# A change to a kernel

A Trainium2 kernel in raw Bass. Each change is traced through the code before it is run; then its result is given, and at the end why.

## The inputs

From the reference program:

~~~python
kernel_name = 'mk_gnn_resnorm_d2_gnn_r32_2594b8'
~~~

The reference program's inputs, by name, type and shape:

~~~text
x: float32 [3125, 16]
src: int32 [103125]
dst: int32 [103125]
edge_attr_13: float32 [103125, 13]
L0_gnn_W1: float32 [16, 16]
L0_gnn_b1: float32 [16]
L0_gnn_W2: float32 [16, 16]
L0_gnn_b2: float32 [16]
L1_gnn_fnet_w1: float32 [13, 32]
L1_gnn_fnet_b1: float32 [32]
L1_gnn_fnet_w2: float32 [32, 256]
L1_gnn_fnet_b2: float32 [256]
L1_gnn_gru_w_ih: float32 [48, 16]
L1_gnn_gru_w_hh: float32 [48, 16]
L1_gnn_gru_b_ih: float32 [48]
L1_gnn_gru_b_hh: float32 [48]
~~~

## The kernel

This version passes the check below. Parts that the changes do not touch are left out, as marked.

~~~python
import concourse.bass as bass
from concourse import mybir
from contextlib import ExitStack
NODES, FEAT, EDGES, EDGE_FEAT, HIDDEN = 3125, 16, 103125, 13, 32
P = 125
NT = NODES // P
TILES = EDGES // P
CH = 11
CHUNKS = TILES // CH
POOL_T = (0, 5, 5, 6, 6)
PE_MAX = CH - min(POOL_T[1:])
POOL_MAX = max(POOL_T)
KEYS, LOWS = 2, 13
HELD = KEYS * LOWS
ROWS = -(-NODES // HELD)
EC = PE_MAX * P
WIN = 8
SLOTS = CH * WIN
SPAN = 64
BLK = 456
BLOCKS = 7
ACCW = BLK * BLOCKS
BASE, TURN = 32, 64
GATES = 3 * FEAT
CW = CH * HIDDEN
XW = CH * WIN * FEAT
QUADS = 17
MLP_T = 6
MLP_ROWS = 1 + MLP_T * EDGE_FEAT
DEG, GCN1, GCN2, GRU1, GRU2 = range(5)
def gnn_kernel(nc, x_in, src_in, src_flat, keys_in, dst_in, first_in, edge_t, w1_in, b1_in, gw1_in, gb1_in, gw2_in, gb2_in,
               w2_in, b2_in, wih_t, whh_t, bih_in, bhh_in, ident_in, iota_in, slot_in, out):
# ... lines 33 to 36 left out
    with ctx:
        def sb(name, shape, dt=f32):
            return ctx.enter_context(nc.sbuf_tensor(name, shape, dt))
        def sem(name):
            return ctx.enter_context(nc.semaphore(name))
# ... lines 42 to 44 left out
        hidden = sb("hidden", [P, TILES * HIDDEN])
        slot_node = sb("slot_node", [SLOTS, CHUNKS])
        ident = sb("ident", [P, P])
        iota = sb("iota", [P, BLK])
        ones = sb("ones", [P, P])
        ones_half = sb("ones_half", [P, FEAT], bf16)
        w2q = sb("w2q", [128, 4, FEAT])
        b2m = sb("b2m", [FEAT, FEAT])
        w2row = sb("w2row", [HIDDEN, FEAT * FEAT])
        gw = [sb("gw1", [FEAT, FEAT]), sb("gw2", [FEAT, FEAT])]
# ... lines 55 to 61 stand in the diff
        low_hot = sb("low_hot", [P, CHUNKS * PE_MAX, LOWS], bf16)
        idx = [sb(f"idx{s}", [P, POOL_MAX], i32) for s in range(4)]
        xsrc = [sb(f"xsrc{s}", [P, CH, FEAT]) for s in range(4)]
        key_row = [sb(f"key_row{s}", [ROWS, EC], f16) for s in range(4)]
        key_hot = [sb(f"key_hot{s}", [ROWS, KEYS * EC + 128 - P], bf16) for s in range(2)]
# ... lines 67 to 70 left out
        slots_sb = [sb(f"slots_sb{s}", [SLOTS, FEAT]) for s in range(2)]
        place = [sb(f"place{s}", [SLOTS, SPAN]) for s in range(2)]
        first_i, first_f, slot_matrix = (hidden[0:CH + 1, (7 + k) * TILES:(7 + k) * TILES + w]
                                         for k, w in enumerate((CHUNKS, CHUNKS, SLOTS)))
        first_i = first_i[0:CH, :].bitcast(i32)
# ... lines 76 to 82 stand in the diff
        wide = scratch[:, 0:ACCW]
        gate_i, gate_h, gate_n = (scratch[:, k * NT * GATES:(k + 1) * NT * GATES]
                                  .rearrange("p (t g) -> p t g", g=GATES) for k in range(3))
        rows = sb("rows", [TURN + FEAT, ACCW])
        acc = rows[0:FEAT, :]
        table_t = rows[TURN:TURN + FEAT, 0:NODES]
        first_dst = rows[BASE:BASE + 1, 0:TILES].bitcast(i32)
        b2row = rows[BASE:BASE + 1, TILES:TILES + FEAT * FEAT]
        x0 = sb("x0", [P, NT, FEAT])
        x1 = sb("x1", [P, NT, FEAT])
        table = sb("table", [P, NT, FEAT])
        parts = sb("parts", [ROWS, 3, HELD * FEAT], bf16)
        picked = sb("picked", [P, PE_MAX * LOWS, FEAT])
        held, left = (picked[0:ROWS, k * HELD:(k + 1) * HELD, :].rearrange("p t f -> p (t f)") for k in range(2))
        y = sb("y", [P, NT, FEAT])
        z = picked[:, 2 * HELD:2 * HELD + NT, :]
        dinv = sb("dinv", [P, NT, 1])
        inv_deg = sb("inv_deg", [P, NT, 1])
        stat = sb("stat", [P, NT, 1])
        var = sb("var", [P, NT, 1])
# ... lines 103 to 107 left out
        g_hidden = hidden_ring[1][:, 0:HIDDEN]
        g_hidden_t = hidden_ring[0][0:HIDDEN, 0:P]
        g_prod = picked[:, 0:FEAT, :]
        g_msg = sb("g_msg", [P, FEAT])
        bank = [ctx.enter_context(nc.psum_tensor(f"bank{i}", [128, 512], f32)) for i in range(8)]
        sum_bank, slot_bank, place_bank, pick_bank, mlp_bank = bank[0:2], bank[2], bank[3], bank[4:8], bank[6:8]
        tables = [None] + [nc.dram_tensor(f"table_dram{k}", [NODES, FEAT], f32).ap() for k in range(1, 5)]
# ... lines 115 to 125 left out
        v_step = sem("v_step")
# ... lines 127 to 136 left out
        key_hot_ready = sem("key_hot_ready")
# ... lines 138 to 147 left out
        slotted = sem("slotted")
# ... lines 149 to 164 left out
        g_added = sem("g_added")
        table_ready = sem("table_ready")
        table_stored = sem("table_stored")
        table_turned = sem("table_turned")
        table_t_ready = sem("table_t_ready")
        node_sums = sem("node_sums")
        node_hidden = sem("node_hidden")
        node_free = sem("node_free")
        rz_in = sem("rz_in")
        rz_out = sem("rz_out")
        n_in = sem("n_in")
        n_out = sem("n_out")
        sqrt_in = sem("sqrt_in")
# ... lines 178 to 184 stand in the diff
            for c in range(4):
                step(c, c % 2, c % 4, c // 4 + 1)
            with nc.Fori(0, QUADS, engines=[eng.engine], hint_back_edge=True) as i:
                for k in range(4, 8):
                    step(i * 4 + k, k % 2, k % 4, i + (k // 4 + 1))
            for c in (72, 73, 74):
                step(c, c % 2, c % 4, c // 4 + 1)
        def later(c, n):
# ... lines 193 to 200 stand in the diff
            sp.dma_start(dst_i, dst_in).then_inc(ints_in, 16)
            sp.dma_start(first_i, first_in).then_inc(ints_in, 16)
            sp.dma_start(first_dst, dst_in[0:1, :]).then_inc(ints_in, 16)
            sp.dma_start(src_i[:, :], src_in).then_inc(ints_in, 16)
            sp.dma_start(low_f.bitcast(i32), src_flat).then_inc(ints_in, 16)
            loads = [(ident[:, :], ident_in), (iota[:, :], iota_in), (keys[:, :], keys_in), (slot_matrix, slot_in),
# ... lines 207 to 214 stand in the diff
                      (bih[:, :], bih_in.to_broadcast([P, GATES])), (bhh[:, :], bhh_in.to_broadcast([P, GATES]))]
            assert len(loads) == N_CONSTS + 1
            for to, what in loads:
                sp.dma_start(to, what).then_inc(consts_in, 16)
            sp.wait_ge(w1_zero, 1)
            for j in range(MLP_T):
                at = slice(j * HIDDEN, (j + 1) * HIDDEN)
                sp.dma_start(w1_blocks[1 + j * EDGE_FEAT:1 + (j + 1) * EDGE_FEAT, at], w1_in).then_inc(w1_in_place, 16)
                sp.dma_start(w1_blocks[0:1, at], b1_in).then_inc(w1_in_place, 16)
            sp.wait_ge(keys_made, 1)
            sp.dma_start(keys_dram, key_f16).then_inc(keys_stored, 16)
            sp.wait_ge(keys_stored, 16)
            def load_keys(ph, c, r):
                if later(c, 4):
                    sp.wait_ge(key_hot_ready, c + ((ph - GCN1) * CHUNKS - 3))
                    sp.sem_inc(load_turn, 1)
                w = (CH - POOL_T[ph]) * P
                sp.dma_start(key_row[r][:, 0:w], keys_flat[:, ds(c * (CH * P) + POOL_T[ph] * P, w)].to_broadcast([ROWS, w])
                             ).then_inc(key_row_in[r], 16)
            def load_edges(c, s, r, n):
                if later(c, 4):
                    sp.wait_ge(mlp_done, c - 3)
                    sp.sem_inc(load_turn, 1)
                sp.dma_start(edges_sb[r][1:MLP_ROWS, :], edge_t[:, ds(c * (2 * P), 2 * P)]).then_inc(edges_in[r], 16)
# ... lines 239 to 244 stand in the diff
                sp.wait_ge(table_stored, 16 * k)
                whole = ROWS - 1
                sp.dma_start(held[0:whole, :], tables[k][0:whole * HELD, :].rearrange("(p t) f -> p (t f)", t=HELD)
                             ).then_inc(held_in, 16)
                rest = (NODES - whole * HELD) * FEAT
                sp.dma_start(held[whole:ROWS, 0:rest], tables[k][whole * HELD:NODES, :].rearrange("(o t) f -> o (t f)", o=1)
                             ).then_inc(held_in, 16)
                def step(c, s, r, n):
# ... lines 253 to 261 stand in the diff
            sp.dma_start(out.rearrange("(p t) f -> p t f", t=NT), y[:, :, :]).then_inc(out_stored, 16)
            sp.wait_ge(out_stored, 16)
        @block.gpsimd
        def _(pool):
            pool.wait_ge(flag_ready, 1)
            general = pool.value_load(flag_i[0:1, 0:1], min_val=0, max_val=1)
            for ph in range(GCN1, GRU2 + 1):
                pool.wait_ge(table_stored, 16 * ph)
                with pool.If(general < 1):
# ... lines 271 to 289 left out
                pool.nop()
        @block.scalar
        def _(act):
# ... lines 293 to 295 left out
            general = act.value_load(flag_i[0:1, 0:1], min_val=0, max_val=1)
# ... lines 297 to 299 left out
            def copy_hidden(ph, c, s):
                if later(c, 2):
                    act.wait_ge(summed, c + (ph * CHUNKS - 1))
                nc.scalar.activation(hidden_ring[s][:, :], hidden[:, ds(c * CW, CW)], ACT.Copy).then_inc(hidden_copied, 1)
            def copy_window(ph, c, s):
                if later(c, 2):
                    act.wait_ge(summed, c + (ph * CHUNKS - 1))
                nc.scalar.activation(window[s][:, :].rearrange("p (j n) -> p j n", n=WIN), onehot[:, ds(c * CH, CH), :], ACT.Copy
                                     ).then_inc(window_copied, 1)
            def copy_sums(ph, c, s):
# ... lines 310 to 312 left out
                if ph >= GRU1:
                    nc.scalar.activation(sums_sb[s][:, :], sum_bank[s][:, 0:CW], ACT.Copy)
                nc.scalar.activation(xsum_sb[s][:, :], sum_bank[s][0:FEAT, CW:CW + SLOTS], ACT.Copy).then_inc(xsum_copied, 1)
            def copy_slots(ph, c, s):
                act.wait_ge(slotted, c + (1 + ph * CHUNKS))
                if later(c, 2):
                    act.wait_ge(placed, c + (ph * CHUNKS - 1))
                nc.scalar.activation(slots_sb[s][:, :], slot_bank[0:SLOTS, 0:FEAT], ACT.Copy).then_inc(slots_copied, 1)
            for ph in range(DEG, GRU2 + 1):
# ... lines 322 to 332 stand in the diff
                            copy_window(ph, c, s)
                        if ph >= GRU1:
                            copy_hidden(ph, c, s)
                        copy_sums(ph, c, s)
                        if ph == DEG:
# ... lines 338 to 342 left out
                with act.Else():
                    if ph == DEG:
                        steps(act, relu_hidden)
                    if ph >= GRU1:
                        with act.Fori(0, TILES) as t:
                            act.wait_ge(g_transposed, t + (2 + (ph - GRU1) * TILES))
                            nc.scalar.activation(g_hidden_t, bank[7][0:HIDDEN, 256:256 + P], ACT.Copy).then_inc(g_hidden_ready, 1)
                act.nop()
                if ph >= GRU1:
                    act.wait_ge(rz_in, ph - GRU1 + 1)
                    nc.scalar.activation(gate_i[:, :, 0:32], gate_i[:, :, 0:32], ACT.Sigmoid).then_inc(rz_out, 1)
                    act.wait_ge(n_in, ph - GRU1 + 1)
                    nc.scalar.activation(gate_n[:, :, 0:16], gate_n[:, :, 0:16], ACT.Tanh).then_inc(n_out, 1)
# ... lines 356 to 359 left out
        def _(dve):
            chained = [0]
            def link(ins):
                chained[0] += 1
                ins.then_inc(v_step, 1)
                dve.wait_ge(v_step, chained[0])
            for free in (g_blocks, g_added, g_transposed, g_prod_ready):
# ... lines 367 to 369 left out
            nc.vector.memset(w1_blocks, 0.0).then_inc(w1_zero, 1)
# ... lines 371 to 378 left out
            dve.wait_ge(consts_in, 16 * (N_CONSTS + 1))
            for src, twice in ((low_f.bitcast(i32), key_f), (src_i[:, :], key_p)):
                link(nc.vector.tensor_copy(twice, src))
                link(nc.vector.tensor_scalar(twice, twice, -float(LOWS // 2), 1.0 / LOWS, ALU.add, ALU.mult))
                link(nc.vector.tensor_scalar(twice, twice, 12582912.0, None, ALU.add))
                link(nc.vector.tensor_scalar(twice, twice, -12582912.0, None, ALU.add))
            nc.vector.tensor_copy(key_f16, key_f).then_inc(keys_made, 1)
            link(nc.vector.tensor_copy(low_f, src_i[:, :]))
            link(nc.vector.scalar_tensor_tensor(low_f, key_p, -float(LOWS), low_f, ALU.mult, ALU.add))
            lows = low_f.rearrange("p (c j) -> p c j", j=CH)
            for j in range(PE_MAX):
                at = low_hot[:, :, :].rearrange("p (c j) w -> p c j w", j=PE_MAX)[:, :, j, :]
                of = lows[:, :, CH - PE_MAX + j:CH - PE_MAX + j + 1].to_broadcast([P, CHUNKS, LOWS])
                last = nc.vector.tensor_tensor(at, of, iota[:, 0:LOWS].rearrange("p (o w) -> p o w", o=1)
                                               .to_broadcast([P, CHUNKS, LOWS]), ALU.is_equal)
            link(last)
# ... lines 395 to 398 left out
            for n0, n1, b in ((0, half, 0), (half, TILES, 1)):
                base = bank[b][0:P, 0:n1 - n0]
                nc.vector.tensor_tensor(rel[:, n0:n1], dst_f[:, n0:n1], base, ALU.subtract)
                chunk_base = base.rearrange("p (c j) -> p c j", j=CH)[:, :, 0:1].to_broadcast([P, (n1 - n0) // CH, CH])
                last = nc.vector.tensor_tensor(from_chunk[:, n0:n1].rearrange("p (c j) -> p c j", j=CH),
                                               dst_f[:, n0:n1].rearrange("p (c j) -> p c j", j=CH), chunk_base, ALU.subtract)
            link(last)
            nc.vector.tensor_copy(slot_node[:, :], bank[2][0:SLOTS, 0:CHUNKS])
            nc.vector.tensor_tensor(onehot[:, :, :], rel.rearrange("p (t o) -> p t o", o=1).to_broadcast([P, TILES, WIN]),
                                    iota[:, 0:WIN].rearrange("p (o w) -> p o w", o=1).to_broadcast([P, TILES, WIN]),
# ... lines 409 to 419 left out
            link(nc.vector.tensor_scalar(flag_f[:, :], bank[3][0:1, 0:1], 0.5, None, ALU.is_ge))
            link(nc.vector.tensor_copy(flag_i[:, :], flag_f[:, :]))
            dve.nop().then_inc(flag_ready, 1)
            general = dve.value_load(flag_i[0:1, 0:1], min_val=0, max_val=1)
            def window_first(c):
                return dve.value_load(first_dst[0:1, ds(c * CH, 1)], min_val=0, max_val=NODES - 1)
            def add_placed(ph, c, s, first):
                dve.wait_ge(placed, c + (1 + ph * CHUNKS))
                if later(c, 1):
                    dve.wait_ge(added, c + ph * CHUNKS)
                nodes = acc[:, ds(first, SPAN)]
                nc.vector.tensor_tensor(nodes, nodes, place_bank[0:FEAT, 0:SPAN], ALU.add).then_inc(added, 1)
            def take_idx(ph, c, r, n):
                if later(c, 4):
                    dve.wait_ge(gathered[ph][r], (n - 1) * (16 * POOL_T[ph]))
                nc.vector.tensor_copy(idx[r][:, 0:POOL_T[ph]], src_i[:, ds(c * CH, POOL_T[ph])]).then_inc(idx_ready, 1)
            def make_key_hot(ph, c, s, r, n):
                dve.wait_ge(key_row_in[r], (n + (ph - GCN1) * SLOT_USES[r]) * 16)
                if later(c, 2):
                    dve.wait_ge(pick_done, c + ((ph - GCN1) * CHUNKS - 1))
                w = (CH - POOL_T[ph]) * P
                for a in range(KEYS):
                    last = nc.vector.tensor_scalar(key_hot[s][:, a * EC:a * EC + w], key_row[r][:, 0:w], keys[:, a:a + 1], None, ALU.is_equal)
                last.then_inc(key_hot_ready, 1)
            def pick_low(ph, c, s, r):
                dve.wait_ge(pick_done, c + (1 + (ph - GCN1) * CHUNKS))
                if later(c, 4):
                    dve.wait_ge(summed, c + (ph * CHUNKS - 3))
                if later(c, 1):
                    dve.wait_ge(xsrc_ready, c + (ph - GCN1) * CHUNKS)
                mine = CH - POOL_T[ph]
                for j in range(0, mine, 2):
                    m = min(2, mine - j) * LOWS
                    low = low_hot[:, ds(c * PE_MAX + (PE_MAX - mine + j), m // LOWS), :]
                    last = nc.vector.tensor_tensor(
                        picked[:, j * LOWS:j * LOWS + m, :], pick_bank[j // 2][0:P, 0:m * FEAT].rearrange("p (m f) -> p m f", f=FEAT),
                        low.rearrange("p j (b o) -> p (j b) o", o=1).to_broadcast([P, m, FEAT]), ALU.mult)
                last.then_inc(picked_low, 1)
                dve.wait_ge(picked_low, c + (1 + (ph - GCN1) * CHUNKS))
                nc.vector.tensor_reduce(xsrc[r][:, POOL_T[ph]:CH, :],
                                        picked[:, 0:mine * LOWS, :].rearrange("p (j b) f -> p j f b", b=LOWS),
                                        AX.X, ALU.add).then_inc(xsrc_ready, 1)
            def split_table(ph):
                dve.wait_ge(held_in, 32 * ph)
                link(nc.vector.tensor_copy(parts[:, 0, :], held))
                link(nc.vector.tensor_tensor(left, held, parts[:, 0, :], ALU.subtract))
# ... lines 466 to 473 left out
            def widen(ph, c, s, r, n):
                dve.wait_ge(gathered[ph][r], n * (16 * POOL_T[ph]))
                if ph >= GRU1:
                    dve.wait_ge(xsrc_ready, c + (1 + (ph - GCN1) * CHUNKS))
                    if later(c, 2):
                        dve.wait_ge(summed, c + (ph * CHUNKS - 1))
                    nc.vector.tensor_tensor(
                        xwin[s].rearrange("p (j n i) -> p j n i", n=WIN, i=FEAT),
# ... lines 482 to 487 stand in the diff
                link(nc.vector.tensor_tensor(y[:, :, :], y[:, :, :], stat[:, :, :].to_broadcast([P, NT, FEAT]), ALU.subtract))
                link(nc.vector.tensor_tensor(z[:, :, :], y[:, :, :], y[:, :, :], ALU.mult))
                link(nc.vector.tensor_reduce(var[:, :, :], z[:, :, :], AX.X, ALU.add))
                nc.vector.tensor_scalar(var[:, :, :], var[:, :, :], 1.0 / FEAT, 1e-5, ALU.mult, ALU.add).then_inc(sqrt_in, 1)
                dve.wait_ge(sqrt_out, turn)
# ... lines 493 to 501 stand in the diff
                            make_key_hot(ph, c + 2, s, (r + 2) % 4, n + (r + 2) // 4)
                        if later(c, 3):
                            add_placed(ph, c - 3, 1 - s, window_first(c - 3))
                        if ph > DEG:
                            if within(c, 3):
                                take_idx(ph, c + 3, (r + 3) % 4, n + (r + 3) // 4)
                            widen(ph, c, s, r, n)
                        if later(c, 1):
                            make_place(ph, c - 1, 1 - s)
# ... lines 511 to 526 stand in the diff
                    with dve.Fori(0, TILES) as t:
                        if ph > DEG:
                            dve.wait_ge(g_blocks, t + (1 + ph * TILES))
                            nc.vector.tensor_copy(g_idx[:, :], src_i[:, ds(t, 1)]).then_inc(g_idx_ready, 1)
                        if ph >= GRU1:
                            dve.wait_ge(g_transposed, t + (1 + (ph - GRU1) * TILES))
                            nc.vector.tensor_copy(g_hidden, hidden[:, ds(t * HIDDEN, HIDDEN)]).then_inc(g_hidden_copied, 1)
                        dve.wait_ge(g_blocks, t + (1 + ph * TILES))
                        for b in range(BLOCKS):
                            last = nc.vector.tensor_scalar(wide[:, b * BLK:(b + 1) * BLK], iota[:, :], float(b * BLK),
                                                           dst_f[:, ds(t, 1)], ALU.add, ALU.is_equal)
                        last.then_inc(g_wide_ready, 1)
                        if ph > DEG:
                            dve.wait_ge(g_gathered[ph], t * 16 + 16)
                        if ph >= GRU1:
                            dve.wait_ge(g_weights, t + (1 + (ph - GRU1) * TILES))
                            nc.vector.tensor_tensor(g_prod, bank[7][0:P, 0:FEAT * FEAT].rearrange("p (i o) -> p i o", o=FEAT),
                                                    g_x[:, :].rearrange("p (i o) -> p i o", o=1).to_broadcast([P, FEAT, FEAT]),
                                                    ALU.mult).then_inc(g_prod_ready, 1)
                            dve.wait_ge(g_prod_ready, t + (2 + (ph - GRU1) * TILES))
                            nc.vector.tensor_reduce(g_msg[:, :], g_prod.rearrange("p i o -> p o i"), AX.X, ALU.add).then_inc(g_msg_ready, 1)
                        dve.wait_ge(g_blocks, t + (2 + ph * TILES))
                        dve.wait_ge(g_added, t + (1 + ph * TILES))
                        for b in range(BLOCKS):
                            part = acc[:, b * BLK:(b + 1) * BLK]
# ... lines 552 to 560 stand in the diff
                    nc.vector.tensor_scalar(stat[:, :, :], count, 1.0, None, ALU.max)
                    nc.vector.tensor_scalar(var[:, :, :], count, 1.0, None, ALU.add).then_inc(sqrt_in, 1)
                    dve.wait_ge(sqrt_out, 1)
                    link(nc.vector.reciprocal(dinv[:, :, :], var[:, :, :]))
                    link(nc.vector.reciprocal(inv_deg[:, :, :], stat[:, :, :]))
# ... lines 566 to 579 stand in the diff
                                                ALU.mult).then_inc(table_ready, 1)
                    else:
                        link(nc.vector.tensor_tensor(y[:, :, :], y[:, :, :], x0[:, :, :], ALU.add))
# ... lines 583 to 614 stand in the diff
        @block.tensor
        def _(pe):
            mm = nc.tensor.matmul
            pe.wait_ge(dst_ready, 1)
            pe.wait_ge(consts_in, 16 * (N_CONSTS + 1))
            half = 35 * CH
            mm(bank[0][0:P, 0:half], ones[0:1, :], dst_f[0:1, 0:half], start=True, stop=True)
            mm(bank[1][0:P, 0:TILES - half], ones[0:1, :], dst_f[0:1, half:TILES], start=True, stop=True)
            mm(bank[2][0:SLOTS, 0:CHUNKS], slot_matrix, first_f, start=True, stop=True).then_inc(bases_ready, 1)
            pe.wait_ge(flags_sum, 1)
            mm(bank[3][0:1, 0:1], stat[:, 0, :], ones[:, 0:1], start=True, stop=True).then_inc(flags_sum, 1)
            pe.wait_ge(flag_ready, 1)
            general = pe.value_load(flag_i[0:1, 0:1], min_val=0, max_val=1)
            pe.wait_ge(onehot_ready, 1)
            pe.wait_ge(ones_set, 1)
            pe.wait_ge(w1_in_place, 16 * 2 * MLP_T)
            def edge_mlp(c, s, r, n):
                pe.wait_ge(edges_in[r], n * 16)
                if later(c, 2):
                    pe.wait_ge(hidden_ready, c - 1)
                for h, tiles in enumerate((MLP_T, CH - MLP_T)):
                    rows, at = 1 + tiles * EDGE_FEAT, h * MLP_T * HIDDEN
# ... lines 637 to 642 stand in the diff
                    pe.wait_ge(picked_low, c + (ph - GCN1) * CHUNKS)
                for j in range(CH - POOL_T[ph]):
                    to = pick_bank[j // 2][:, (j % 2) * LOWS * FEAT:(j % 2 + 1) * LOWS * FEAT]
                    for a in range(KEYS):
                        for k in range(3):
                            last = mm(to, key_hot[s][:, a * EC + j * P:a * EC + j * P + 128], parts[:, k, a * LOWS * FEAT:(a + 1) * LOWS * FEAT],
                                      start=(a == 0 and k == 0), stop=(a == KEYS - 1 and k == 2))
                last.then_inc(pick_done, 1)
            def window_sums(ph, c, s, r, n):
                if later(c, 2):
                    pe.wait_ge(xsum_copied, c + (ph * CHUNKS - 1))
                if ph == DEG:
                    mm(sum_bank[s][0:FEAT, CW:CW + SLOTS], ones_half[:, :], onehot[:, ds(c * CH, CH), :],
# ... lines 656 to 658 left out
                pe.wait_ge(window_copied, c + (1 + (ph - GCN1) * CHUNKS))
                pe.wait_ge(xsrc_ready, c + (1 + (ph - GCN1) * CHUNKS))
                if ph >= GRU1:
                    pe.wait_ge(xwin_ready, c + (1 + (ph - GRU1) * CHUNKS))
                    pe.wait_ge(hidden_copied, c + (1 + (ph - GRU1) * CHUNKS))
                for j in range(CH):
                    if ph >= GRU1:
                        win = xwin[s][:, j * 128:(j + 1) * 128].rearrange("p (n i) -> p n i", i=FEAT)
                        for q in range(4):
                            mm(sum_bank[s][q * 32:(q + 1) * 32, j * 32:(j + 1) * 32],
                               hidden_ring[s][:, j * HIDDEN:(j + 1) * HIDDEN], win[:, :, q * 4:(q + 1) * 4],
                               start=True, stop=True, tile_position=(0, 32 * q))
                    last = mm(sum_bank[s][0:FEAT, CW + j * WIN:CW + (j + 1) * WIN], xsrc[r][:, j, :],
                              window[s][:, j * WIN:(j + 1) * WIN], start=True, stop=True)
                last.then_inc(summed, 1)
            def slot_sums(ph, c, s):
# ... lines 675 to 680 stand in the diff
                    for r in range(4):
                        mm(to, part[:, r, :], w2q[:, r, :], start=(r == 0), stop=False)
                    mm(to, xsum_sb[s][:, :], b2m[:, :], start=False, stop=True).then_inc(slotted, 1)
                else:
                    mm(to, xsum_sb[s][:, :], ident[0:FEAT, 0:FEAT], start=True, stop=True).then_inc(slotted, 1)
            def place_slots(ph, c, s):
                pe.wait_ge(slots_copied, c + (1 + ph * CHUNKS))
# ... lines 688 to 707 stand in the diff
                            slot_sums(ph, c - 1, 1 - s)
                        if later(c, 2):
                            place_slots(ph, c - 2, s)
# ... lines 711 to 718 stand in the diff
                    place_slots(ph, 74, 0)
                with pe.Else():
# ... lines 721 to 726 stand in the diff
                            pe.wait_ge(g_hidden_copied, t + (1 + (ph - GRU1) * TILES))
                            mm(bank[7][0:HIDDEN, 256:256 + P], g_hidden, ident[:, :],
                               start=True, stop=True).then_inc(g_transposed, 1)
                            pe.wait_ge(g_hidden_ready, t + (1 + (ph - GRU1) * TILES))
                            weights = bank[7][0:P, 0:FEAT * FEAT]
                            mm(weights, g_hidden_t, w2row[:, :], start=True, stop=False)
                            mm(weights, ones[BASE:BASE + 1, :], b2row, start=False, stop=True).then_inc(g_weights, 1)
                            pe.wait_ge(g_msg_ready, t + (1 + (ph - GRU1) * TILES))
                        if ph > DEG:
                            pe.wait_ge(g_gathered[ph], t * 16 + 16)
                        what = ones[:, 0:FEAT] if ph == DEG else g_x[:, :] if ph <= GCN2 else g_msg[:, :]
                        pe.wait_ge(g_wide_ready, t + (1 + ph * TILES))
                        pe.wait_ge(g_added, t + (1 + ph * TILES))
# ... lines 740 to 745 stand in the diff
                    for t in range(NT):
                        last = mm(bank[7][0:P, t * FEAT:(t + 1) * FEAT], acc_view(t), ident[0:FEAT, 0:FEAT], start=True, stop=True)
# ... lines 748 to 762 stand in the diff
    import concourse.bacc as bacc
    from concourse.bass_utils import run_bass_kernel_spmd
    def flat(name, shape):
        return np.ascontiguousarray(np.asarray(inputs[name]).reshape(shape))
    def turned(name, shape):
        return np.ascontiguousarray(np.asarray(inputs[name]).reshape(shape).T)
    slot_matrix = np.concatenate([np.kron(np.eye(CH), np.ones((1, WIN))), np.tile(np.arange(WIN), (1, CH))])
    slot_matrix[0] -= 1
    edge_rows = np.zeros((2 * MLP_T * EDGE_FEAT, CHUNKS, P), np.float32)
    edge_rows[0:CH * EDGE_FEAT] = np.asarray(inputs["edge_attr_13"]).reshape(CHUNKS, CH, P, EDGE_FEAT).transpose(
        1, 3, 0, 2).reshape(CH * EDGE_FEAT, CHUNKS, P)
    arrays = {
        "x": flat("x", (NODES, FEAT)),
        "src": turned("src", (TILES, P)), "src_flat": flat("src", (P, TILES)),
        "keys": np.arange(ROWS * KEYS, dtype=np.float32).reshape(ROWS, KEYS), "dst": turned("dst", (TILES, P)),
        "first": np.ascontiguousarray(np.asarray(inputs["dst"])[::P].reshape(CHUNKS, CH).T),
        "edge_t": np.ascontiguousarray(edge_rows.reshape(2, MLP_T * EDGE_FEAT, CHUNKS, P).transpose(1, 2, 0, 3)).reshape(
            MLP_T * EDGE_FEAT, CHUNKS * 2 * P),
        "w1": flat("L1_gnn_fnet_w1", (EDGE_FEAT, HIDDEN)), "b1": flat("L1_gnn_fnet_b1", (1, HIDDEN)),
        "gw1": flat("L0_gnn_W1", (FEAT, FEAT)), "gb1": flat("L0_gnn_b1", (1, FEAT)),
        "gw2": flat("L0_gnn_W2", (FEAT, FEAT)), "gb2": flat("L0_gnn_b2", (1, FEAT)),
        "w2": flat("L1_gnn_fnet_w2", (HIDDEN, FEAT * FEAT)), "b2": flat("L1_gnn_fnet_b2", (1, FEAT * FEAT)),
        "wih_t": turned("L1_gnn_gru_w_ih", (GATES, FEAT)), "whh_t": turned("L1_gnn_gru_w_hh", (GATES, FEAT)),
        "bih": flat("L1_gnn_gru_b_ih", (1, GATES)), "bhh": flat("L1_gnn_gru_b_hh", (1, GATES)),
        "ident": np.eye(P, dtype=np.float32),
# ... lines 788 to 791 left out
    args = [nc.dram_tensor(f"in_{n}", a.shape, mybir.dt.from_np(a.dtype), kind="ExternalInput").ap()
            for n, a in arrays.items()]
    out = nc.dram_tensor("out", (NODES, FEAT), mybir.dt.float32, kind="ExternalOutput").ap()
# ... lines 795 to 797 left out
~~~

## The check

Each version is built for the chip and then run in the instruction-level simulator with its race detector on. The run must end, and the outputs must be finite and agree with the reference within bounds. A version can fail by a data race, a semaphore race, a deadlock, NaN or inf, wrong values, a read of memory that it has not written, or a refusal by the build. The simulator fills memory that was never written with NaN and refuses most reads of bytes that still belong to an earlier tile.

## Change 1, to the kernel above

~~~diff
--- before.py
+++ after.py
@@ -55,7 +55,6 @@
         gb = [sb("gb1", [P, FEAT]), sb("gb2", [P, FEAT])]
         wih = sb("wih", [FEAT, GATES])
         whh = sb("whh", [TURN + FEAT, GATES])[TURN:TURN + FEAT, :]
-        gw_self = [sb(f"gw_self{k}", [TURN + FEAT, FEAT])[TURN:TURN + FEAT, :] for k in range(2)]
         bih = sb("bih", [P, GATES])
         bhh = sb("bhh", [P, GATES])
         keys = sb("keys", [ROWS, KEYS])
@@ -76,7 +75,7 @@
         dst_i = hidden[:, 6 * TILES:7 * TILES].bitcast(i32)
         low_f, key_f, key_p = (hidden[:, k * TILES:(k + 1) * TILES] for k in (2, 3, 4))
         key_f16 = hidden[:, 5 * TILES:6 * TILES].bitcast(f16)[:, 0:TILES]
-        w1_blocks = key_row[0][0:MLP_ROWS, 0:2 * MLP_T * HIDDEN].bitcast(f32)
+        w1_blocks = key_row[3][0:MLP_ROWS, 0:2 * MLP_T * HIDDEN].bitcast(f32)
         scratch = sb("scratch", [P, 3 * NT * GATES])
         edges_sb = [scratch[0:MLP_ROWS, r * 2 * P:(r + 1) * 2 * P] for r in range(4)]
         xwin = [scratch[:, s * XW:(s + 1) * XW] for s in range(2)]
@@ -178,7 +177,7 @@
         sqrt_out = sem("sqrt_out")
         out_ready = sem("out_ready")
         out_stored = sem("out_stored")
-        N_CONSTS = 21
+        N_CONSTS = 19
         SLOT_USES = [len(range(r, CHUNKS, 4)) for r in range(4)]
         ROOTS = (DEG, GCN2, GRU2)
         def steps(eng, step):
@@ -193,8 +192,11 @@
             return not isinstance(c, int) or c >= n
         def within(c, ahead):
             return not isinstance(c, int) or c + ahead < CHUNKS
+        acc_turned = acc[:, 0:NODES].rearrange("f (p t) -> f t p", t=NT)
         def acc_view(t):
-            return acc[:, 0:NODES].rearrange("f (p t) -> f t p", t=NT)[:, t, :]
+            return acc_turned[:, t, :]
+        HIDDEN_AT = ((7, 0, 0, 10), (2, 16, 10, 20), (3, 64, 20, NT))
+        INPUT_AT = ((0, 0, 0, 10), (1, 0, 10, 20), (4, 0, 20, NT))
         block = ctx.enter_context(nc.Block())
         @block.sync
         def _(sp):
@@ -207,8 +209,7 @@
                      (x0[:, :, :], x_in.rearrange("(p t) f -> p t f", t=NT)),
                      (b2m[:, :], b2_in.rearrange("a (i o) -> (a i) o", o=FEAT)), (b2row, b2_in),
                      (w2row[:, :], w2_in), (gw[0][:, :], gw1_in), (gw[1][:, :], gw2_in),
-                     (wih[:, :], wih_t), (whh, whh_t),
-                     (gw_self[0], gw1_in), (gw_self[1], gw2_in)]
+                     (wih[:, :], wih_t), (whh, whh_t)]
             loads += [(w2q[q * HIDDEN:(q + 1) * HIDDEN, :, :],
                        w2_in[:, q * 64:(q + 1) * 64].rearrange("k (i o) -> k i o", o=FEAT)) for q in range(4)]
             loads += [(gb[0][:, :], gb1_in.to_broadcast([P, FEAT])), (gb[1][:, :], gb2_in.to_broadcast([P, FEAT])),
@@ -239,6 +240,10 @@
             sp.wait_ge(flag_ready, 1)
             general = sp.value_load(flag_i[0:1, 0:1], min_val=0, max_val=1)
             steps(sp, load_edges)
+            with sp.If(general < 1):
+                load_keys(GCN1, 0, 0)
+                load_keys(GCN1, 1, 1)
+            sp.nop()
             for k in range(1, 5):
                 sp.wait_ge(table_ready, k)
                 sp.dma_start(tables[k].rearrange("(p t) f -> p t f", t=NT), table[:, :, :]).then_inc(table_stored, 16)
@@ -253,9 +258,11 @@
                     if within(c, 2):
                         load_keys(k, c + 2, (r + 2) % 4)
                 with sp.If(general < 1):
-                    load_keys(k, 0, 0)
-                    load_keys(k, 1, 1)
                     steps(sp, step)
+                    if k < GRU2:
+                        for c in range(2):
+                            sp.wait_ge(key_hot_ready, (k - GCN1) * CHUNKS + (73 + c))
+                            load_keys(k + 1, c, c)
                 sp.nop()
             sp.wait_ge(table_stored, 64)
             sp.wait_ge(out_ready, 1)
@@ -322,11 +329,16 @@
                 if ph == GRU1:
                     act.wait_ge(hidden_ready, CHUNKS)
                 if ph > DEG:
-                    act.wait_ge(table_turned, ph)
-                    for b in range(7):
-                        w = min(4, NT - 4 * b) * P
-                        last = nc.scalar.activation(table_t[:, 4 * b * P:4 * b * P + w], bank[b][0:FEAT, 0:w], ACT.Copy)
-                    last.then_inc(table_t_ready, 1)
+                    for k, banks in enumerate((range(4, 7), range(4))):
+                        act.wait_ge(table_turned, 2 * ph - 1 + k)
+                        for b in banks:
+                            t0, t1 = 4 * b, min(4 * b + 4, NT)
+                            if ph <= GCN2:
+                                last = nc.scalar.activation(acc_turned[:, t0:t1, :],
+                                                            bank[b][0:FEAT, 0:(t1 - t0) * P].rearrange("f (t p) -> f t p", p=P), ACT.Copy)
+                            else:
+                                last = nc.scalar.activation(table_t[:, t0 * P:t1 * P], bank[b][0:FEAT, 0:(t1 - t0) * P], ACT.Copy)
+                        last.then_inc(table_t_ready, 1)
                 with act.If(general < 1):
                     def step(c, s, r, n):
                         if ph > DEG:
@@ -482,6 +494,8 @@
                         xsrc[r][:, :, :].rearrange("p j (o i) -> p j o i", o=1).to_broadcast([P, CH, WIN, FEAT]),
                         onehot[:, ds(c * CH, CH), :].rearrange("p j (n o) -> p j n o", o=1).to_broadcast([P, CH, WIN, FEAT]),
                         ALU.mult).then_inc(xwin_ready, 1)
+            def over_nodes(row, tiles):
+                return row.rearrange("p (o g) -> p o g", o=1).to_broadcast([P, tiles, row.shape[1]])
             def normalise(to, turn):
                 link(nc.vector.tensor_reduce(stat[:, :, :], y[:, :, :], AX.X, ALU.add))
                 link(nc.vector.tensor_scalar(stat[:, :, :], stat[:, :, :], 1.0 / FEAT, None, ALU.mult))
@@ -493,9 +507,10 @@
                 link(nc.vector.reciprocal(var[:, :, :], var[:, :, :]))
                 return nc.vector.tensor_tensor(to, y[:, :, :], var[:, :, :].to_broadcast([P, NT, FEAT]), ALU.mult)
             for ph in range(DEG, GRU2 + 1):
+                if ph == DEG or ph >= GRU1:
+                    link(nc.vector.memset(acc[:, :], 0.0))
                 if ph > DEG:
                     split_table(ph)
-                link(nc.vector.memset(acc[:, :], 0.0))
                 with dve.If(general < 1):
                     def step(c, s, r, n):
                         if ph > DEG and within(c, 2):
@@ -511,16 +526,18 @@
                         if ph > DEG and within(c, 1):
                             pick_low(ph, c + 1, 1 - s, (r + 1) % 4)
                     if ph > DEG:
-                        for c in range(3):
-                            take_idx(ph, c, c, 1)
-                        make_key_hot(ph, 0, 0, 0, 1)
-                        make_key_hot(ph, 1, 1, 1, 1)
                         pick_low(ph, 0, 0, 0)
                     steps(dve, step)
                     make_place(ph, 74, 0)
-                    for c in (72, 73, 74):
-                        add_placed(ph, c, c % 2, window_first(c))
+                    for c, first in [(c, window_first(c)) for c in (72, 73, 74)]:
+                        add_placed(ph, c, c % 2, first)
                     dve.wait_ge(added, (ph + 1) * CHUNKS)
+                    dve.nop().then_inc(node_free, 1)
+                    if ph < GRU2:
+                        for c in range(3):
+                            take_idx(ph + 1, c, c, 1)
+                        make_key_hot(ph + 1, 0, 0, 0, 1)
+                        make_key_hot(ph + 1, 1, 1, 1, 1)
                 with dve.Else():
                     if ph == DEG:
                         dve.wait_ge(mlp_done, CHUNKS)
@@ -552,9 +569,20 @@
                             last = nc.vector.tensor_tensor(part, part, bank[b][0:FEAT, 0:BLK], ALU.add)
                         last.then_inc(g_added, 1)
                     dve.wait_ge(g_added, 1 + (ph + 1) * TILES)
+                    dve.nop().then_inc(node_free, 1)
                 if ph < GRU2:
-                    link(nc.vector.memset(held, 0.0))
-                dve.nop().then_inc(node_free, 1)
+                    nc.vector.memset(held, 0.0)
+                if ph >= GRU1:
+                    dve.wait_ge(node_hidden, ph - GRU1 + 1)
+                    for b, c0, t0, t1 in HIDDEN_AT:
+                        w = (t1 - t0) * GATES
+                        last = nc.vector.tensor_tensor(gate_h[:, t0:t1, :], bank[b][0:P, c0:c0 + w].rearrange("p (t g) -> p t g", g=GATES),
+                                                       over_nodes(bhh[:, :], t1 - t0), ALU.add)
+                    link(last)
+                    nc.vector.tensor_tensor(gate_h[:, :, 0:32], gate_h[:, :, 0:32], over_nodes(bih[:, 0:32], NT), ALU.add)
+                dve.nop().then_inc(v_step, 1)
+                chained[0] += 1
+                dve.wait_ge(v_step, chained[0])
                 dve.wait_ge(node_sums, ph + 1)
                 if ph == DEG:
                     count = bank[7][0:P, 0:NT * FEAT].rearrange("p (t f) -> p t f", f=FEAT)[:, :, 0:1]
@@ -566,14 +594,11 @@
                     nc.vector.tensor_tensor(table[:, :, :], x0[:, :, :], dinv[:, :, :].to_broadcast([P, NT, FEAT]),
                                             ALU.mult).then_inc(table_ready, 1)
                 elif ph <= GCN2:
-                    edges_part, self_part = (bank[b][0:P, 0:NT * FEAT].rearrange("p (t f) -> p t f", f=FEAT) for b in (7, 6))
-                    link(nc.vector.tensor_copy(y[:, :, :], edges_part))
-                    link(nc.vector.tensor_tensor(y[:, :, :], y[:, :, :], self_part, ALU.add))
-                    link(nc.vector.tensor_tensor(y[:, :, :], y[:, :, :], dinv[:, :, :].to_broadcast([P, NT, FEAT]), ALU.mult))
-                    link(nc.vector.tensor_tensor(y[:, :, :], y[:, :, :], gb[ph - GCN1][:, :].rearrange("p (o f) -> p o f", o=1)
-                                                 .to_broadcast([P, NT, FEAT]), ALU.add))
+                    sums = bank[7][0:P, 0:NT * FEAT].rearrange("p (t f) -> p t f", f=FEAT)
+                    link(nc.vector.tensor_tensor(y[:, :, :], sums, dinv[:, :, :].to_broadcast([P, NT, FEAT]), ALU.mult))
+                    link(nc.vector.tensor_tensor(y[:, :, :], y[:, :, :], over_nodes(gb[ph - GCN1][:, :], NT), ALU.add))
                     dve.wait_ge(table_stored, 16 * ph)
-                    dve.wait_ge(table_turned, ph)
+                    dve.wait_ge(table_turned, 2 * ph)
                     if ph == GCN1:
                         link(nc.vector.tensor_scalar(y[:, :, :], y[:, :, :], 0.0, None, ALU.max))
                         nc.vector.tensor_tensor(table[:, :, :], y[:, :, :], dinv[:, :, :].to_broadcast([P, NT, FEAT]),
@@ -583,32 +608,25 @@
                         link(normalise(x1[:, :, :], 2))
                         nc.vector.tensor_copy(table[:, :, :], x1[:, :, :]).then_inc(table_ready, 1)
                 else:
-                    def wide3(ap, w):
-                        return ap.to_broadcast([P, NT, w])
-                    def bias(ap, w):
-                        return ap.rearrange("p (o g) -> p o g", o=1).to_broadcast([P, NT, w])
-                    for b in range(3):
-                        t0, t1 = 10 * b, min(10 * b + 10, NT)
-                        w = (t1 - t0) * GATES
-                        nc.vector.tensor_tensor(gate_i[:, t0:t1, :], bank[b][0:P, 0:w].rearrange("p (t g) -> p t g", g=GATES),
-                                                inv_deg[:, t0:t1, :].to_broadcast([P, t1 - t0, GATES]), ALU.mult)
-                        last = nc.vector.tensor_tensor(gate_h[:, t0:t1, :], bank[3 + b][0:P, 0:w].rearrange("p (t g) -> p t g", g=GATES),
-                                                       bhh[:, :].rearrange("p (o g) -> p o g", o=1).to_broadcast([P, t1 - t0, GATES]), ALU.add)
+                    for b, c0, t0, t1 in INPUT_AT:
+                        last = nc.vector.tensor_tensor(gate_i[:, t0:t1, :],
+                                                       bank[b][0:P, c0:c0 + (t1 - t0) * GATES].rearrange("p (t g) -> p t g", g=GATES),
+                                                       inv_deg[:, t0:t1, :].to_broadcast([P, t1 - t0, GATES]), ALU.mult)
                     link(last)
-                    link(nc.vector.tensor_tensor(gate_i[:, :, :], gate_i[:, :, :], bias(bih[:, :], GATES), ALU.add))
                     nc.vector.tensor_tensor(gate_i[:, :, 0:32], gate_i[:, :, 0:32], gate_h[:, :, 0:32], ALU.add).then_inc(rz_in, 1)
+                    link(nc.vector.tensor_tensor(gate_i[:, :, 32:48], gate_i[:, :, 32:48], over_nodes(bih[:, 32:48], NT), ALU.add))
                     dve.wait_ge(rz_out, ph - GRU1 + 1)
                     link(nc.vector.tensor_tensor(gate_n[:, :, 0:16], gate_i[:, :, 0:16], gate_h[:, :, 32:48], ALU.mult))
                     nc.vector.tensor_tensor(gate_n[:, :, 0:16], gate_n[:, :, 0:16], gate_i[:, :, 32:48], ALU.add).then_inc(n_in, 1)
                     dve.wait_ge(n_out, ph - GRU1 + 1)
                     link(nc.vector.tensor_tensor(y[:, :, :], table[:, :, :], gate_n[:, :, 0:16], ALU.subtract))
                     link(nc.vector.tensor_tensor(y[:, :, :], y[:, :, :], gate_i[:, :, 16:32], ALU.mult))
-                    link(nc.vector.tensor_tensor(y[:, :, :], y[:, :, :], gate_n[:, :, 0:16], ALU.add))
                     if ph == GRU1:
                         dve.wait_ge(table_stored, 16 * ph)
-                        dve.wait_ge(table_turned, ph)
-                        nc.vector.tensor_copy(table[:, :, :], y[:, :, :]).then_inc(table_ready, 1)
+                        dve.wait_ge(table_turned, 2 * ph)
+                        nc.vector.tensor_tensor(table[:, :, :], y[:, :, :], gate_n[:, :, 0:16], ALU.add).then_inc(table_ready, 1)
                     else:
+                        link(nc.vector.tensor_tensor(y[:, :, :], y[:, :, :], gate_n[:, :, 0:16], ALU.add))
                         link(nc.vector.tensor_tensor(y[:, :, :], y[:, :, :], x1[:, :, :], ALU.add))
                         link(normalise(z[:, :, :], 3))
                         nc.vector.tensor_copy(y[:, :, :], z[:, :, :]).then_inc(out_ready, 1)
@@ -637,6 +655,13 @@
                     last = mm(mlp_bank[s][0:P, at:at + tiles * HIDDEN], edges_sb[r][0:rows, h * P:(h + 1) * P],
                               w1_blocks[0:rows, 0:tiles * HIDDEN], start=True, stop=True)
                 last.then_inc(mlp_done, 1)
+            def hidden_gates(k):
+                b, c0, t0, t1 = HIDDEN_AT[k]
+                for t in range(t0, t1):
+                    at = c0 + (t - t0) * GATES
+                    last = mm(bank[b][0:P, at:at + GATES], table_t[:, t * P:(t + 1) * P], whh, start=True, stop=True)
+                if t1 == NT:
+                    last.then_inc(node_hidden, 1)
             def pick(ph, c, s):
                 pe.wait_ge(key_hot_ready, c + (1 + (ph - GCN1) * CHUNKS))
                 if later(c, 1):
@@ -675,6 +700,8 @@
                 pe.wait_ge(xsum_copied, c + (1 + ph * CHUNKS))
                 if later(c, 1):
                     pe.wait_ge(slots_copied, c + ph * CHUNKS)
+                if ph >= GRU1 and isinstance(c, int) and c == 1:
+                    hidden_gates(1)
                 to = slot_bank[0:SLOTS, 0:FEAT]
                 if ph >= GRU1:
                     part = sums_sb[s][:, :].rearrange("p (m r) -> p r m", r=4)
@@ -688,20 +715,24 @@
                 pe.wait_ge(place_ready, c + (1 + ph * CHUNKS))
                 if later(c, 1):
                     pe.wait_ge(added, c + ph * CHUNKS)
+                if ph >= GRU1 and isinstance(c, int) and c == 1:
+                    hidden_gates(2)
                 mm(place_bank[0:FEAT, 0:SPAN], slots_sb[s][:, :], place[s][:, :], start=True, stop=True).then_inc(placed, 1)
             for ph in range(DEG, GRU2 + 1):
                 if ph > DEG:
                     pe.wait_ge(table_ready, ph)
-                    for t in range(NT):
-                        last = mm(bank[t // 4][0:FEAT, (t % 4) * P:(t % 4 + 1) * P], table[:, t, :], ident[:, :],
-                                  start=True, stop=True)
-                    last.then_inc(table_turned, 1)
-                    pe.wait_ge(table_t_ready, ph)
+                    for tiles in (range(16, NT), range(16)):
+                        for t in tiles:
+                            last = mm(bank[t // 4][0:FEAT, (t % 4) * P:(t % 4 + 1) * P], table[:, t, :], ident[:, :],
+                                      start=True, stop=True)
+                        last.then_inc(table_turned, 1)
                 with pe.If(general < 1):
                     def step(c, s, r, n):
                         if ph > DEG and within(c, 1):
                             pick(ph, c + 1, 1 - s)
                         window_sums(ph, c, s, r, n)
+                        if ph >= GRU1 and isinstance(c, int) and c == 1:
+                            hidden_gates(0)
                         if ph == DEG:
                             edge_mlp(c, s, r, n)
                         if later(c, 1):
@@ -711,8 +742,10 @@
                     if ph == GRU1:
                         pe.wait_ge(hidden_ready, CHUNKS)
                     if ph > DEG:
+                        pe.wait_ge(table_t_ready, 2 * ph - 1)
                         pe.wait_ge(parts_ready, ph)
                         pick(ph, 0, 0)
+                        pe.wait_ge(table_t_ready, 2 * ph)
                     steps(pe, step)
                     place_slots(ph, 73, 1)
                     slot_sums(ph, 74, 0)
@@ -721,6 +754,8 @@
                     if ph == DEG:
                         steps(pe, edge_mlp)
                         pe.wait_ge(hidden_ready, CHUNKS)
+                    else:
+                        pe.wait_ge(table_t_ready, 2 * ph)
                     with pe.Fori(0, TILES) as t:
                         if ph >= GRU1:
                             pe.wait_ge(g_prod_ready, t + (1 + (ph - GRU1) * TILES))
@@ -740,6 +775,10 @@
                         for b in range(BLOCKS):
                             last = mm(bank[b][0:FEAT, 0:BLK], what, wide[:, b * BLK:(b + 1) * BLK], start=True, stop=True)
                         last.then_inc(g_blocks, 1)
+                    if ph >= GRU1:
+                        pe.wait_ge(g_added, 1 + (ph + 1) * TILES)
+                        for k in range(3):
+                            hidden_gates(k)
                 pe.nop()
                 pe.wait_ge(node_free, ph + 1)
                 if ph == DEG:
@@ -748,15 +787,13 @@
                     last.then_inc(node_sums, 1)
                 elif ph <= GCN2:
                     for t in range(NT):
-                        at = slice(t * FEAT, (t + 1) * FEAT)
-                        mm(bank[7][0:P, at], acc_view(t), gw[ph - GCN1][:, :], start=True, stop=True)
-                        last = mm(bank[6][0:P, at], table_t[:, t * P:(t + 1) * P], gw_self[ph - GCN1], start=True, stop=True)
+                        last = mm(bank[7][0:P, t * FEAT:(t + 1) * FEAT], acc_view(t), gw[ph - GCN1][:, :], start=True, stop=True)
                     last.then_inc(node_sums, 1)
                 else:
-                    for t in range(NT):
-                        at = slice((t % 10) * GATES, (t % 10 + 1) * GATES)
-                        mm(bank[t // 10][0:P, at], acc_view(t), wih[:, :], start=True, stop=True)
-                        last = mm(bank[3 + t // 10][0:P, at], table_t[:, t * P:(t + 1) * P], whh, start=True, stop=True)
+                    for b, c0, t0, t1 in INPUT_AT:
+                        for t in range(t0, t1):
+                            at = c0 + (t - t0) * GATES
+                            last = mm(bank[b][0:P, at:at + GATES], acc_view(t), wih[:, :], start=True, stop=True)
                     last.then_inc(node_sums, 1)
 def kernel(**inputs):
     import numpy as np
~~~

### Trace

1. The hunks in order.
- `gw_self` goes; two [80,16] f32 tensors are freed.
- `w1_blocks` moves from `key_row[0]` to `key_row[3]`.
- `N_CONSTS` becomes 19.
- `acc_turned`, `HIDDEN_AT` (banks 7, 2, 3) and `INPUT_AT` (banks 0, 1, 4) are new, and two loads are dropped.
- SP preloads key rows 0 and 1 of the next phase.
- ACT copies the turned table in two halves, into `acc` for GCN and `table_t` for GRU.
- DVE gains `over_nodes`, zeroes `acc` only in DEG and GRU, moves `take_idx`/`make_key_hot` for the first chunks to the previous phase, and signals `node_free` earlier.
- DVE adds hidden gates early, and the gate and GCN arithmetic is regrouped.
- PE gains `hidden_gates`, `node_hidden` and split turning, and drops the `gw_self` products.

2. Constants. The list holds 12 entries up to `whh`, 4 for `w2q` and 4 biases, making 20 = `N_CONSTS + 1`. The assert and both waits of 16*20 agree. No printed line still reads `gw_self`.

3. `w1_blocks` in `key_row[3]`: 79 rows of 121, and 384 f16 = 192 f32 columns of 750 f16. Can a key load overwrite it while the MLP runs? SP's new loads after `load_edges` touch `key_row[0]` and `[1]` only. `key_row[3]` is first loaded for chunk 3 at GCN1 step 1, behind `table_ready` 1, hence behind all DEG matmuls. The move is what makes the early load safe.

4. Key preloads between phases. Chunk 72 was the last user of row 0; its `make_key_hot` brings `key_hot_ready` to (k-1)*75+73, exactly the wait for c=0. Chunk 73 gives +74 for c=1. The earlier DMA on each `key_row_in[r]` has landed by then, so no two DMAs share a semaphore in flight. Chunk 2 of the next phase reuses row 2 (last chunk 74), but SP issues it behind the next `table_ready`. DVE waits (1+(ph+1-1)*SLOT_USES[r])*16, and the issue order matches. SP needs only steps DVE has already passed, so there is no cycle.

5. `make_key_hot(ph+1, 0/1)` writes `key_hot[0]` and `[1]` without a `pick_done` wait. Might PE still read them? `pick_low(74)` already waited for `pick_done` 75*ph, covering chunks 73 and 74. In DEG no pick exists. `take_idx(ph+1)` overwrites `idx[0..2]`, last gathered by chunks 72, 73, 74; each `widen` waited for `gathered`. The counts of `idx_ready` and `key_hot_ready` keep their order. Steps then start at c+2 and c+3, so no chunk is repeated.

6. Split turning. Tiles 16..24 write banks 4, 5, 6, tiles 0..15 banks 0..3. `table_turned` rises to 2ph-1 and 2ph; ACT waits 2*ph-1+k; DVE waits 2*ph before rewriting `table`. PE's `pick(ph,0,0)` writes banks 4..6 after `table_t_ready` 2ph-1, when ACT has left those banks. ACT meanwhile reads 0..3, DVE reads 4..6. `window_sums` into bank 0 follows the 2*ph wait. The Else branch waits for 2*ph as well.

7. ACT into `acc`. Node n = 25p+t; `acc_turned[:, t, p]` is column 25p+t, and `table[:, t, :]` transposed supplies it. The last piece is t 24..25, shape [16,1,125] both sides. Columns 3125..3191 are not rewritten in GCN, but DEG zeroed them and later placements add zeros there. Does DVE's first add precede ACT's write? `add_placed` waits `placed`, which PE issues after `table_t_ready` 2ph. In the general branch `g_blocks` has the same cover. PE's old reads of `acc` precede the turning in its own queue. GCN sums become W·(edges + self), equal to the two removed products.

8. `hidden_gates` ranges: bank 7 columns 0..479, bank 2 columns 16..495, bank 3 columns 64..303; all fit 512. GRU picks use five tiles, j//2 up to 2, so banks 4..6 only and bank 7 is free. Trips: step 1 emits k=0; step 2 calls `slot_sums(1)` and emits k=1; step 3 calls `place_slots(1)` and emits k=2 with `node_hidden`. In the Fori c is not an int, and 72..74 differ from 1, so there is one increment per phase.

9. Collisions there. k=1 follows `slots_copied` for chunk 0, so ACT is out of bank 2. k=2 follows `added` for chunk 0, so DVE is out of bank 3. Do later start flags destroy the gates? The Trainium skill's PSUM page says `first_mm` clears bits, not data; no gate matmul accumulates, and none falls inside the `slot_sums` group. Row tiles: gate operands start at partition 64; the next bank 2 writer uses 128 rows and the next bank 3 writer 88 rows, both overlapping that row group. The preceding writers of those banks were already consumed. `table_t` is stable until the next turning.

10. `node_free` now comes from a nop without a link. The skill's PSUM page warns that a nop's increment does not prove earlier engine work finished. Here `dve.wait_ge(added, (ph+1)*CHUNKS)` or the `g_added` wait precedes it, so `acc` is complete. PE then writes banks 0, 1, 4 (or 7 in DEG and GCN), while DVE reads only 7, 2, 3 in GRU: disjoint.

11. The second nop increments `v_step` after an unlinked `memset(held)` and an unlinked `gate_h` add. It may fire early; does anything rely on it? `gate_h` is next read after `link(last)` of the input multiply, a later instruction of the strict FIFO vector queue. `held` is next written by DMA behind `table_ready`, also from a later completed instruction. `chained` counts the nop, and no other `v_step` increment is outstanding.

12. `gate_h` is scratch 1200..2399, overlapping `xwin`. PE's last `xwin` read precedes the last `placed`, which DVE saw. The general `wide` reads are covered by `g_blocks`.

13. Arithmetic: r and z get input/deg + hidden + bhh + bih; n gets input/deg + bih + r*(hidden + bhh). This is the same formula. While ACT applies sigmoid to `gate_i[:,:,0:32]`, DVE alters `gate_i[:,:,32:48]`; the elements are disjoint, though interleaved. GRU1 writes `table` from linked `y` after `table_stored` and `table_turned`. Each DVE operation reads at most one PSUM tensor.

14. General branch: `hidden_gates` waits for `g_added` 1+(ph+1)*TILES, after which banks 2, 3, 7 are unread. SP, DVE and PE all take matching branches.

15. No fault was found. The riskiest new accesses are ACT's seed of `acc`, closed by PE's `table_t_ready` 2*ph wait, and the unlinked work before the nop, closed by `link(last)`. A small risk remains in the interleaved gate update and unseen lines. The forecast is a pass.

Verdict before the run: it passes the check (chance of passing: 84 in 100).

### Result

The version failed with a data race.

~~~text
PsumBankConflict: PSUM bank conflict (core 0): PE WRITE(bank2) and the earlier PE WRITE(bank2) both use PSUM bank 2, partitions 0-31, and nothing orders them: the earlier instruction is PE instruction #8189 and engine PE is only synchronized with PE instructions through #8094. PSUM collision: two Tensor Engine matmuls from different row tiles (stationary operands at SBUF partitions 64 and 0, tiling mode 32x128) write the same PSUM bank quadrant (partitions 0-124 and 0-87) without ordering. The PE array runs different row tiles of one tiling mode concurrently; on trn2 this is NRT error 1004 (PSUM_COLLISION) at 4 or more fp32 columns per matmul and silently wrong sums at 1-2 columns.
Prior Instruction I-8072 :  PE Matmult out=[dt.float32@bank2_set+448:[[512, 125], [1, 48]]] in=[dt.float32@whh_set+3072:[[48, 16], [1, 48]], dt.float32@rows_set+206663:[[3192, 16], [1, 125]]] start_tensor_calc=True stop_tensor_calc=True tile_size=(32, 128) tile_position=(64, 0) 
Current Instruction I-8077 :  PE Matmult out=[dt.float32@bank2_set:[[512, 88], [1, 16]]] in=[dt.float32@b2m_set:[[16, 16], [1, 16]], dt.float32@xsum_sb1_set:[[88, 16], [1, 88]]] start_tensor_calc=False stop_tensor_calc=True tile_size=(32, 128) tile_position=(0, 0)  update:S[slotted]++1
~~~

## Trying a fix

Both writes are PE's. The earlier one, I-8072 (#8189), is the last product of `hidden_gates(1)`: bank 2 column 16+9*48 = 448, operands at partition 64. The current one, I-8077, is `mm(to, xsum_sb[s][:, :], b2m[:, :], ...)` of chunk 1, row tile 0. Step 9 checked only the 128-row `w2q` products between them; this 16-row product shares mode 32x128. The inserted call follows both waits of `slot_sums`, so PE is synchronized only through #8094. A repair can put a completion PE waits for between them. After `table_t_ready` 2*ph bank 2 is already free. Emitting the gates before `window_sums` of chunk 0 puts them ahead of `summed`; ACT answers with `xsum_copied`, which `slot_sums` 0 awaits. Bank 3's next writers have 88 rows; bank 7 has none in this branch. Neither needs moving.

~~~diff
--- before.py
+++ after.py
@@ -701,6 +701,4 @@
                 if later(c, 1):
                     pe.wait_ge(slots_copied, c + ph * CHUNKS)
-                if ph >= GRU1 and isinstance(c, int) and c == 1:
-                    hidden_gates(1)
                 to = slot_bank[0:SLOTS, 0:FEAT]
                 if ph >= GRU1:
@@ -731,4 +729,6 @@
                         if ph > DEG and within(c, 1):
                             pick(ph, c + 1, 1 - s)
+                        if ph >= GRU1 and isinstance(c, int) and c == 0:
+                            hidden_gates(1)
                         window_sums(ph, c, s, r, n)
                         if ph >= GRU1 and isinstance(c, int) and c == 1:
~~~

The chain from the bank 2 gates through `summed` and `xsum_copied` reaches PE before any 16-row product writes bank 2. ACT has finished its turned-table reads there, and `slot_sums` writes only columns 0 to 15, leaving the gates' data. `hidden_gates(2)` is still last, so `node_hidden` keeps its count. No semaphore or space is added. The remaining risk is a later fault that this stop hid, in the gate sums or the unlinked nop. Chance of passing: 81 in 100.

The patched version passed the check.

The pass confirms that gates emitted before `window_sums` of chunk 0 are ordered ahead of the 16-row product; the patched version was not run on a chip. The wait of `copy_sums` for `summed`, on which the chain rests, stands in lines 310 to 312, which are left out. The patch cures the fault and adds no wait. It gives up the gates' place behind `slot_sums`' waits in chunk 1, so chunk 0's window sums now queue behind ten more matmuls. An increment on the last of them, with a PE wait before the `b2m` product, should also serve.

## Why change 1 failed

The deciding rule is in the message and on the Trainium skill's PSUM page: different row tiles of one tiling mode must not write one bank and quadrant unordered. Disjoint columns do not help.

Before the change, the `whh` products went to `bank[3 + t // 10]`, the `wih` products to `bank[t // 10]` and the self products to bank 6, so the gate products never shared bank 2 with the slot sums between two waits of PE.

Such a collision harms trn2: both matmuls are wider than the four columns from which it is an error. Whether the four 128-row matmuls in between keep the two apart on silicon is left open here, as no chip was run.

The trace in hindsight. Step 9 went wrong. It says "the next bank 2 writer uses 128 rows and the next bank 3 writer 88 rows, both overlapping that row group". It looked only at the next writer and took a full-height matmul as a separator, which no rule it cites grants. Listing start partition and row count for every bank 2 matmul up to the next suitable PE wait would have shown two row tiles of one mode.

Step 8 counts one `node_hidden` increment per phase, and that holds in the patched version too: the group that ends at `NT` is still emitted last.

Step 11 holds. FIFO order alone does not make a same-engine read safe by the skill's VectorE page, but the step also names `link(last)` of the input multiply, which stands between the `gate_h` add and the read of its columns 32 to 47. For columns 0 to 31 the same link stands before the `rz_in` add. The patched version keeps those lines.

To carry over. When small-K matmuls are moved into a PSUM bank that other matmuls share, list the row tile (start partition and rows) of every writer of the same quadrants of that bank, from the last wait before them to the next wait after them through which PE learns that the earlier writes have completed, not only the next writer, and look for different row tiles of one tiling mode; disjoint columns do not separate them, and full-height matmuls between them did not satisfy the checker here.
